# A change to a kernel

A Trainium2 kernel in raw Bass. Each change is traced through the code before it is run; then its result is given, and at the end why.

## The inputs

From the reference program:

~~~python
kernel_name = 'mk_gps_d2_gnn_r8_07d691'
~~~

The reference program's inputs, by name, type and shape:

~~~text
x: float32 [2000, 256]
src: int32 [64000]
dst: int32 [64000]
edge_attr_128: float32 [64000, 128]
edge_attr_16: float32 [64000, 16]
edge_attr_4: float32 [64000, 4]
edge_weight: float32 [64000]
L0_gnn_w1: float32 [256, 64]
L0_gnn_b1: float32 [64]
L0_gnn_kw1: float32 [128, 32]
L0_gnn_kb1: float32 [32]
L0_gnn_kw2: float32 [32, 4160]
L0_gnn_kb2: float32 [4160]
L0_gnn_w2: float32 [64, 256]
L0_gnn_b2: float32 [256]
L0_gnn_g_in: float32 [256]
L0_gnn_be_in: float32 [256]
L0_gnn_m_in: float32 [256]
L0_gnn_v_in: float32 [256]
L0_gnn_g_msg: float32 [64]
L0_gnn_be_msg: float32 [64]
L0_gnn_m_msg: float32 [64]
L0_gnn_v_msg: float32 [64]
L0_gnn_g_upd: float32 [64]
L0_gnn_be_upd: float32 [64]
L0_gnn_m_upd: float32 [64]
L0_gnn_v_upd: float32 [64]
L0_gnn_g_out: float32 [256]
L0_gnn_be_out: float32 [256]
L0_gnn_m_out: float32 [256]
L0_gnn_v_out: float32 [256]
L0_mix_w_qkv: float32 [256, 768]
L0_mix_b_qkv: float32 [768]
L0_mix_kln_g: float32 [32]
L0_mix_kln_b: float32 [32]
L0_mix_vln_g: float32 [32]
L0_mix_vln_b: float32 [32]
L0_mix_w1: float32 [256, 256]
L0_mix_b1: float32 [256]
L0_mix_w2: float32 [256, 256]
L0_mix_b2: float32 [256]
L0_ffn_weight: float32 [256, 256]
L0_ffn_bias: float32 [256]
L1_gnn_W_up0: float32 [64, 64]
L1_gnn_W_up1: float32 [64, 64]
L1_gnn_M1: float32 [16, 64]
L1_gnn_M2: float32 [64, 64]
L1_gnn_M3: float32 [64, 64]
L1_gnn_M4: float32 [64, 256]
L1_gnn_W_lin0: float32 [64, 64]
L1_gnn_W_lin1: float32 [64, 64]
L1_gnn_Wsc0: float32 [64, 64]
L1_gnn_Wsc1: float32 [64, 64]
L1_gnn_Wc0: float32 [64, 5]
L1_gnn_Wc1: float32 [64, 4]
L1_gnn_WB0: float32 [64, 64]
L1_gnn_WB1: float32 [64, 64]
L1_gnn_gamma0: float32 [64]
L1_gnn_beta0: float32 [64]
L1_gnn_gamma1: float32 [64]
L1_mix_Wqkv: float32 [1536, 256]
L1_mix_Wout: float32 [256, 512]
L1_mix_bout: float32 [256]
L1_ffn_attention_mask: float32 [8, 1, 1, 512]
L1_ffn_wr: float32 [256, 1]
L1_ffn_br: float32 [1]
L1_ffn_w1: float32 [256, 1024]
L1_ffn_b1: float32 [1024]
L1_ffn_w2: float32 [1024, 256]
L1_ffn_b2: float32 [256]
~~~

## The kernel

This version passes the check below. Parts that the changes do not touch are left out, as marked.

~~~python
from contextlib import ExitStack
import concourse.bass as bass
from concourse import mybir
F32 = mybir.dt.float32
I32 = mybir.dt.int32
ALU = mybir.AluOpType
ACT = mybir.ActivationFunctionType
AX = mybir.AxisListType
P = 128
N, D, E = 2000, 256, 64000
NT = (N + P - 1) // P
NPAD = NT * P
LAST = N - (NT - 1) * P
ET = E // P
WIN = 8
NW = N + WIN
H = 64
KH = 32
GR = 5
BODY = 2 * GR
ITERS = ET // BODY
NG = 2 * ITERS + 1
MP = 3 * (ITERS + 1)
GE = GR * P
NCH = 500
EPS = 1e-5
SMALL = 1720
NA = 7
ARENA = 32352
RING = 7744
SEL = N // 2 - 1
class Area:
    def __init__(self, tensor, start, end):
        self.tensor, self.at, self.end = tensor, start, end
    def take(self, n):
        a = self.at
        self.at += n
        assert self.at <= self.end, (self.at, self.end)
        return self.tensor[:, a:a + n]
def build(nc, A, out):
    ctx = ExitStack()
    with ctx:
        def sb(name, cols, dt=F32, parts=P):
            return ctx.enter_context(nc.sbuf_tensor(name, [parts, cols], dt))
        def sem(name):
            return ctx.enter_context(nc.semaphore(name))
        arena = sb("arena", ARENA)
        ring = sb("ring", RING)
        XT = sb("XT", 2 * NPAD)[:, :].rearrange("p (k n) -> p k n", k=2)
        src = sb("src", ET, I32)
        dstF = sb("dstF", ET)
        ewt = sb("ewt", ET + GR)
        LO = sb("LO", ET)
        base = sb("base", ET)
        dloc = sb("dloc", ET + GR)
        baseI = sb("baseI", ET, I32, 1)
        vacc = sb("vacc", NW)
        curI = sb("curI", 2 * GR, I32)
        small = sb("small", SMALL)
        npassI = sb("npassI", 2, I32, 1)
        ps = ctx.enter_context(nc.psum_tensor("ps", [P, 8, 512], F32))
        sm = Area(small, 0, SMALL)
        ident = sm.take(P)
        iota8 = sm.take(WIN)
# ... lines 65 to 99 left out
        def rows(off):
            return arena[:, off:off + NT * D].rearrange("p (t d) -> p t d", d=D)
        def cols(off, k=2):
            return arena[:, off:off + k * NPAD].rearrange("p (k n) -> p k n", k=k)
        YT = cols(0)
        ROW = rows(4096)
        YROW = rows(8192)
        LT = cols(12288)
        H1T = LT
        MT = arena[0:H, 16384:16384 + NPAD]
        KC = arena[:, 18432:18432 + NT * 512].rearrange("p (t g c) -> p t g c", t=NT, c=32)
        MROW = arena[:, 26624:26624 + NT * H].rearrange("p (t h) -> p t h", h=H)
        SQ = arena[:, 27648:28672].rearrange("p (b c) -> p b c", b=2)
# ... lines 113 to 119 left out
        VS = a1.take(NT * 16)
        r0 = Area(ring, 0, RING)
        MR = r0.take(BODY * (H + 1 + KH)).rearrange("p (s c) -> p s c", s=BODY)
        RM = r0.take(2 * GR * WIN * KH).rearrange("p (g t w q) -> p g t w q", g=2, t=GR, w=WIN)
        EA = r0.take(2 * GE).rearrange("p (g e) -> p g e", g=2)
        SW = r0.take(2 * GR * WIN).rearrange("p (g t w) -> p g t w", g=2, t=GR)
        W2S = sb("W2S", 16 * H)[:, :].rearrange("p (q j) -> p q j", q=16)
        wfT = sb("wfT", 512)[:, :].rearrange("p (k c) -> p k c", k=2)
        ru = r0.at
        U = ring[0:H, ru:ru + NPAD]
# ... lines 130 to 132 left out
        KVM = r0.take(2 * P).rearrange("p (g c) -> p g c", g=2)
        AM = r0.take(512).rearrange("p (g c) -> p g c", g=2)
        GM = r0.take(512).rearrange("p (g c) -> p g c", g=2)
# ... lines 136 to 150 left out
        m2 = a2.take(P)
        m3 = a2.take(P)
        m4 = a2.take(D)
        UPR = rows(26752)
# ... lines 155 to 162 left out
        a3 = Area(arena, 4096 + NA * NPAD, 26112)
        G1 = a3.take(BODY * D).rearrange("p (s c) -> p s c", s=BODY)
        PP = a3.take(BODY * 8 * H).rearrange("p (s b c) -> p s b c", s=BODY, b=8)
        a3b = Area(arena, 26752, ARENA)
        R1 = a3b.take(GE)
        R2 = a3b.take(GE)
        R3 = a3b.take(GE)
        RBF = a3b.take(GE * 2).rearrange("p (g e) -> p g e", g=2)
        S4 = a3b.take(2 * GR * 4 * WIN).rearrange("p (g t k w) -> p g t k w", g=2, t=GR, k=4)
        OH = a3b.take(2 * GR * WIN).rearrange("p (g t w) -> p g t w", g=2, t=GR)
        shv = a3b.take(ET * 4).rearrange("p (t k) -> p t k", k=4)
        AR = arena[:, 18432:22528].rearrange("p (t b c) -> p t b c", b=4, c=64)
        BR = arena[:, 4096:8192].rearrange("p (t b c) -> p t b c", b=4, c=64)
        TMP = [arena[:, 8192 + 1024 * i:9216 + 1024 * i].rearrange("p (t c) -> p t c", c=64) for i in range(4)]
        BT = cols(12320)
        OT = cols(18432)
        HT = cols(12320, 8)
        WB = arena[:, 28704:28704 + NPAD]
# ... lines 181 to 189 left out
        fw1 = ring[:, 0:2048].rearrange("p (k c) -> p k c", k=2)
        fw2 = r4.take(2048).rearrange("p (m c) -> p m c", m=8)
        OUTR = XT.rearrange("p k n -> p (k n)").rearrange("p (t d) -> p t d", d=D)
        junk = XT[:, 0, 0:N]
        mtab = nc.dram_tensor("mtab", [NPAD, H], F32, kind="Internal").ap()
        utab = nc.dram_tensor("utab", [NPAD, D], F32, kind="Internal").ap()
        lod = nc.dram_tensor("lod", [ET], F32, kind="Internal").ap()
        S = {n: sem(n) for n in (
# ... lines 198 to 203 left out
            "s_u", "s_ue", "s_o0", "s_w1", "s_ff", "s_up", "s_upr", "s_utab", "s_w4",
            "s_kv1", "s_k1c", "s_k1s", "s_v1r", "s_v1std", "s_v1n", "s_kvt1", "s_kvm1", "s_A1", "s_Am1", "s_G1", "s_Gm1",
            "s_y1", "s_xt3", "s_acc1", "s_mlp", "s_silu", "s_T", "s_prod", "s_seg1", "s_rmw1", "s_curI1", "s_oh",
# ... lines 207 to 210 left out
        gath = [sem(f"gath{k}") for k in range(BODY)]
# ... lines 212 to 215 left out
        NLOAD = {}
        def outer(slot):
            return ps[:, 2 + slot % GR, 0:P]
        def affine(slot):
            return ps[0:H + 1 + KH, 2 + slot % GR, P:P + WIN]
        def sums(T):
            return ps[:, 6 + T % 2, 0:NA * WIN].rearrange("p (h w) -> p h w", h=NA)
        def weights_of(T):
            return ps[:, 2 + T % 4, 0:D]
        def vload(eng):
            eng.wait_ge(S["s_npass"], 1)
            return eng.value_load(npassI[0:1, 0:1], min_val=1, max_val=N // WIN + 1)
        @block.sync
        def _(sp):
            def ld(dst, a, s):
                NLOAD[s] = NLOAD.get(s, 0) + 1
                return sp.dma_start(dst, a).then_inc(S[s], 16)
# ... lines 233 to 263 left out
            def load_ea(count, group, par):
                sp.wait_ge(S["s_er"], count)
                sp.dma_start(EA[:, par, :], A["eaT"][:, bass.ds(group * GE, GE)]).then_inc(eal[par], 16)
            with sp.Fori(0, npass) as j:
                sp.wait_ge(S["s_er"], j * NG + 2)
                sp.sem_inc(S["s_step"], 1)
# ... lines 270 to 273 left out
                sp.sem_inc(S["s_step"], 1)
# ... lines 275 to 280 left out
            for d_, n_ in ((wl.rearrange("p k c -> p (k c)"), "wl"), (bdb.rearrange("p k c -> p (k c)"), "bdb"),
# ... lines 282 to 284 left out
                ld(d_, A[n_], "s_w4")
            sp.wait_ge(S["s_upr"], 8)
            sp.dma_start(utab.rearrange("(t p) h -> p t h", p=P), UPR).then_inc(S["s_utab"], 16)
            sp.wait_ge(S["s_xt3"], 8)
            sp.wait_ge(S["s_utab"], 16)
            sp.dma_start(shv.rearrange("p t k -> p (t k)"), A["sh"]).then_inc(S["s_utab"], 16)
            ld(fw1.rearrange("p k c -> p (k c)"), A["fw1"], "s_w4")
            with sp.Fori(0, npass) as j:
                sp.wait_ge(S["s_mlp"], j * MP + 6)
                sp.sem_inc(S["s_step"], 1)
                with sp.Fori(0, (ITERS + 2) // 2) as i:
                    for g in range(2):
                        sp.wait_ge(S["s_mlp"], j * MP + 3 * (2 * i + g) + 1)
                        sp.dma_start(RBF[0:32, g, :],
                                     A["rbf"][bass.ds((2 * i + g) * 32, 32), :]).then_inc(rbl[g], 16)
                sp.wait_ge(rbl[1], (j + 1) * ((ITERS + 2) // 2) * 16)
                sp.sem_inc(S["s_step"], 1)
            for t in range(NT):
# ... lines 303 to 307 left out
        def _(pool):
            npass = vload(pool)
            def gathers(j, i, table, width, ring_, done, used, copied):
                for h in range(2):
                    t0 = i * BODY + h * GR
                    pool.wait_ge(used, j * ET + t0 + GR)
                    pool.sem_inc(S["s_step"], 1)
                    pool.tensor_copy(curI[:, h * GR:(h + 1) * GR], src[:, bass.ds(t0, GR)]).then_inc(copied, 1)
                    pool.wait_ge(copied, j * 2 * ITERS + 2 * i + h + 1)
                    pool.sem_inc(S["s_step"], 1)
                    for k in range(GR):
                        slot = h * GR + k
                        pool.indirect_dma_start(ring_[:, slot, 0:width], None, table,
                                                bass.IndirectOffsetOnAxis(ap=curI[:, slot:slot + 1], axis=0)
                                                ).then_inc(done[slot], 16)
            pool.wait_ge(S["s_mtab"], 16)
            with pool.Fori(0, npass) as j:
                with pool.Fori(0, ITERS) as i:
                    gathers(j, i, mtab, H, MR, gath, S["s_seg"], S["s_curI"])
            pool.wait_ge(S["s_utab"], 32)
            pool.wait_ge(S["s_xt3"], 8)
            with pool.Fori(0, npass) as j:
                with pool.Fori(0, ITERS) as i:
                    gathers(j, i, utab, D, G1, gath, S["s_prod"], S["s_curI1"])
        @block.scalar
        def _(act):
            n = [0]
            def link(ins):
                n[0] += 1
                ins.then_inc(S["s_act"], 1)
                act.wait_ge(S["s_act"], n[0])
            def rows_and_std(v):
                if v:
                    for i in range(NT // 2):
                        act.wait_ge(rowT[v], i + 1)
                        act.activation(ROW[:, 2 * i:2 * i + 2, :].rearrange("p t d -> p (t d)"),
                                       ps[:, 4 + i % 4, :], ACT.Copy).then_inc(row[v], 1)
                act.wait_ge(lnvar[v], 1)
                act.activation(std, var, ACT.Sqrt).then_inc(lnstd[v], 1)
            def cols_out(v):
                for i in range(NT // 2):
                    c, k = divmod(i, 2)
                    act.wait_ge(colT[v], i + 1)
                    act.activation(YT[:, k, 512 * c:512 * c + 512], ps[:, i % 4, :], ACT.Copy).then_inc(col[v], 1)
# ... lines 352 to 384 left out
            def relu(par, lead, free):
                act.wait_ge(S["s_er"], lead)
                act.wait_ge(S["s_seg"], free)
                act.activation(MR[:, par * GR:(par + 1) * GR, H + 1:],
                               ps[:, par, 0:GR * KH].rearrange("p (t q) -> p t q", t=GR),
                               ACT.Relu).then_inc(S["s_rready"], 1)
# ... lines 391 to 418 left out
            def silu(count, dst, free=None):
                act.wait_ge(S["s_mlp"], count + 6)
                if free is not None:
                    act.wait_ge(*free)
                act.activation(dst.rearrange("p (b e) -> p b e", b=2), ps[:, 0:2, 0:GE // 2],
                               ACT.Silu).then_inc(S["s_silu"], 1)
            mp = MP
            with act.Fori(0, npass) as j:
                silu(j * mp + 1, R1)
                silu(j * mp + 2, R2)
                silu(j * mp + 3, R3, (S["s_T"], j * ET + 1))
                with act.Fori(0, ITERS) as i:
                    silu(j * mp + 3 * i + 4, R1)
                    silu(j * mp + 3 * i + 5, R2)
                    silu(j * mp + 3 * i + 6, R3, (S["s_T"], j * ET + BODY * i + BODY + 1))
# ... lines 434 to 459 left out
        def _(pe):
            def to_rows(v):
                pe.wait_ge(xtd[v], 1)
                for i in range(NT // 2):
                    if i >= 4:
                        pe.wait_ge(row[v], i - 3)
                    for t in range(2):
                        for k in range(2):
                            tr = pe.transpose(ps[:, 4 + i % 4, t * D + k * P:t * D + (k + 1) * P],
                                              XT[:, k, (2 * i + t) * P:(2 * i + t + 1) * P], ident)
                    tr.then_inc(rowT[v], 1)
            def to_cols(v):
                for i in range(NT // 2):
                    c, k = divmod(i, 2)
                    pe.wait_ge(lny[v], 4 * c + 4)
                    if i >= 4:
                        pe.wait_ge(col[v], i - 3)
                    for t in range(4):
                        tr = pe.transpose(ps[:, i % 4, t * P:(t + 1) * P], YROW[:, 4 * c + t, k * P:(k + 1) * P], ident)
                    tr.then_inc(colT[v], 1)
# ... lines 480 to 551 left out
            pe.sem_inc(S["s_seg"], BODY)
            def edge_net(par, loaded, free):
                pe.wait_ge(eal[par], loaded)
                pe.wait_ge(S["s_rready"], free) if free is not None else None
                for t in range(GR):
                    r = ps[:, par, t * KH:(t + 1) * KH]
                    pe.matmul(r, ones[0:1, :], kb1r[0:1, 0:KH], start=True, stop=False)
                    mm = pe.matmul(r, EA[:, par, t * P:(t + 1) * P], kw1, start=False, stop=True)
                mm.then_inc(S["s_er"], 1)
            def segments(j, i, g):
                T = j * ET + i * BODY + g * GR
                pe.wait_ge(S["s_mask"], j * NG + 2 * i + g + 1)
                for t in range(GR):
                    slot = g * GR + t
                    pe.wait_ge(gath[slot], (j * ITERS + i + 1) * 16)
                    pe.wait_ge(S["s_rmw"], T + t + 1)
                    for h in range(2):
                        pe.matmul(outer(slot)[h * H:(h + 1) * H, :], MR[:, slot, 0:H],
                                  RM[:, g, t, :, h * 16:(h + 1) * 16], start=True, stop=True)
                    pe.matmul(affine(slot), MR[:, slot, :],
                              SW[:, g, t, :], start=True, stop=True).then_inc(S["s_seg"], 1)
# ... lines 573 to 649 left out
            for i in range(8):
# ... lines 651 to 653 left out
                for k in range(2):
                    mm = pe.matmul(ps[:, i % 4, :], GM1[:, k, o * P:(o + 1) * P], YT[:, k, 512 * c:512 * c + 512],
                                   start=(k == 0), stop=(k == 1))
                mm.then_inc(S["s_y1"], 1)
            pe.wait_ge(S["s_xt3"], 8)
            pe.wait_ge(S["s_utab"], 32)
            pe.wait_ge(S["s_acc1"], 1)
            pe.sem_inc(S["s_mlp"], 6)
            pe.sem_inc(S["s_T"], 1)
            pe.sem_inc(S["s_seg1"], BODY)
            def layer(w, src_, rows_, after):
                pe.wait_ge(*after)
                for b in range(2):
                    mm = pe.matmul(ps[:, b, 0:GE // 2], w[0:rows_, :], src_[0:rows_, b * (GE // 2):(b + 1) * (GE // 2)],
                                   start=True, stop=True)
                mm.then_inc(S["s_mlp"], 1)
            mp = MP
            def weights(j, i, u, k):
                if k == 0:
                    pe.wait_ge(S["s_silu"], j * mp + 3 * i + 3)
                pe.wait_ge(S["s_prod"], j * ET + i * BODY + k + BODY - 3)
                h = k // GR
                pe.matmul(weights_of(u * BODY + k), R3[h * H:(h + 1) * H, (k % GR) * P:(k % GR + 1) * P], m4[h * H:(h + 1) * H, :],
                          start=True, stop=True).then_inc(S["s_T"], 1)
            def segment(j, i, u, k):
                T = j * ET + i * BODY + k
                pe.wait_ge(S["s_prod"], T + BODY + 1)
                pe.wait_ge(S["s_rmw1"], T + 1)
                o = sums(u * BODY + k)
                S4k = S4[:, k // GR, k % GR, :, :]
                for pair, (a, y0, y1) in enumerate(((0, 0, 1), (1, 0, 1), (2, 1, 3), (4, 1, 4))):
                    mm = pe.matmul(o[:, a:a + y1 - y0, :], PP[:, k, 2 * pair:2 * pair + 2, :], S4k[:, y0:y1, :],
                                   start=True, stop=True)
                mm.then_inc(S["s_seg1"], 1)
            with pe.Fori(0, npass) as j:
                def first(par, n_loaded, c):
                    pe.wait_ge(rbl[par], n_loaded)
                    layer(m1, RBF[:, par, :], 32, (S["s_silu"], c))
                pe.wait_ge(rbl[0], (j * ((ITERS + 2) // 2) + 1) * 16)
                for b in range(2):
                    mm = pe.matmul(ps[:, b, 0:GE // 2], m1[0:32, :], RBF[0:32, 0, b * (GE // 2):(b + 1) * (GE // 2)],
                                   start=True, stop=True)
                mm.then_inc(S["s_mlp"], 1)
                layer(m2, R1, P, (S["s_silu"], j * mp + 1))
                layer(m3, R2, P, (S["s_silu"], j * mp + 2))
                with pe.Fori(0, ITERS // 2) as i2:
                    for u in range(2):
                        i = 2 * i2 + u
                        for k in range(BODY):
                            weights(j, i, u, k)
                            if k == 1:
                                first(1 - u, (j * ((ITERS + 2) // 2) + i2 + 1 + u) * 16, j * mp + 3 * i + 3)
                            if k == 4:
                                layer(m2, R1, P, (S["s_silu"], j * mp + 3 * i + 4))
                            if k == BODY - 1:
                                layer(m3, R2, P, (S["s_silu"], j * mp + 3 * i + 5))
                            if k >= 2:
                                segment(j, i, u, k - 2)
                        segment(j, i, u, BODY - 2)
                        segment(j, i, u, BODY - 1)
                pe.wait_ge(S["s_silu"], (j + 1) * mp)
                pe.wait_ge(rbl[1], (j + 1) * ((ITERS + 2) // 2) * 16)
            pe.wait_ge(S["s_base1"], 1)
            pe.wait_ge(S["s_w4"], 16 * NLOAD["s_w4"])
            for i in range(NT // 2):
                if i >= 4:
# ... lines 720 to 751 left out
            for c in range(4):
# ... lines 753 to 780 left out
        def _(dve):
            n = [0]
            def link(ins):
                n[0] += 1
                ins.then_inc(S["s_dve"], 1)
                dve.wait_ge(S["s_dve"], n[0])
# ... lines 787 to 806 left out
            dve.wait_ge(S["s_idx"], 32)
# ... lines 808 to 834 left out
            def centre(w, g, c):
                wv = w.rearrange("p (g c) -> p g c", c=c)
                m = wmean[0:w.shape[0], 0:g]
                link(dve.tensor_reduce(m, wv, AX.X, ALU.add))
                link(dve.tensor_scalar(m, m, 1.0 / c, None, ALU.mult))
                link(dve.tensor_tensor(wv, wv, m.unsqueeze(2).broadcast_to([w.shape[0], g, c]), ALU.subtract))
# ... lines 841 to 891 left out
            def windows(done):
                dve.tensor_tensor(dloc[:, 0:ET], dstF[:, :], base[:, :], ALU.subtract)
                dve.tensor_copy(baseI[:, :], base[0:1, :]).then_inc(S["s_oh"], 1)
                dve.wait_ge(S["s_oh"], done)
            def next_windows(done):
                dve.tensor_scalar(base[:, :], base[:, :], float(WIN), float(N), ALU.add,
                                  ALU.min).then_inc(S["s_oh"], 1)
                dve.wait_ge(S["s_oh"], done)
            def onehot(out_, t0, count, sem_):
                dve.tensor_tensor(out_, iota8.unsqueeze(1).broadcast_to([P, GR, WIN]),
                                  dloc[:, bass.ds(t0, GR)].unsqueeze(2).broadcast_to([P, GR, WIN]),
                                  ALU.is_equal).then_inc(sem_, 1)
                dve.wait_ge(sem_, count)
            dve.sem_inc(S["s_rmw"], GR)
            with dve.Fori(0, npass) as j:
# ... lines 907 to 925 left out
                def add(i, g):
                    for t in range(GR):
                        slot = g * GR + t
                        T = j * ET + i * BODY + slot
                        b = dve.value_load(baseI[0:1, bass.ds(i * BODY + slot, 1)], min_val=0, max_val=N)
                        dve.wait_ge(S["s_seg"], T + BODY + 1)
                        dve.wait_ge(S["s_rmw"], T + GR)
                        a = acc[:, bass.ds(b, WIN), :]
                        dve.tensor_tensor(a, a, outer(slot).rearrange("p (n q) -> p n q", q=16), ALU.add)
                        v = vacc[0:H + 1 + KH, bass.ds(b, WIN)]
                        dve.tensor_tensor(v, v, affine(slot), ALU.add).then_inc(S["s_rmw"], 1)
# ... lines 937 to 998 left out
            dve.memset(acc1, 0.0).then_inc(S["s_acc1"], 1)
            dve.wait_ge(S["s_acc1"], 1)
            link(dve.tensor_copy(base[:, :], LO[:, :]))
            dve.wait_ge(S["s_utab"], 32)
            dve.sem_inc(S["s_prod"], BODY)
            dve.sem_inc(S["s_rmw1"], 2)
            OHB = None
            with dve.Fori(0, npass) as j:
                per = 2 + 4 * ITERS
                b0 = npass * (2 + 2 * NG)
                windows(b0 + j * per + 1)
                dve.sem_inc(S["s_step"], 1)
                def scaled(i, g):
                    c = b0 + j * per + 1 + 2 * (2 * i + g)
                    t0 = i * BODY + g * GR
                    dve.wait_ge(S["s_seg1"], j * ET + (2 * i + g) * GR + GR)
                    onehot(OH[:, g, :, :], t0, c + 1, S["s_oh"])
                    dve.tensor_tensor(
                        S4[:, g, :, :, :], OH[:, g, :, :].unsqueeze(2).broadcast_to([P, GR, 4, WIN]),
                        shv[:, bass.ds(t0, GR), :].unsqueeze(3).broadcast_to([P, GR, 4, WIN]),
                        ALU.mult).then_inc(S["s_oh"], 1)
                    dve.wait_ge(S["s_oh"], c + 2)
                def products(i, u, slot):
                    T = j * ET + i * BODY + slot
                    dve.wait_ge(S["s_T"], T + 2)
                    dve.wait_ge(gath[slot], ((npass + j) * ITERS + i + 1) * 16)
                    dve.wait_ge(S["s_seg1"], T + 1)
                    tp = weights_of(u * BODY + slot).rearrange("p (b c) -> p b c", b=4)
                    x = G1[:, slot, :].rearrange("p (b c) -> p b c", b=4)
                    dve.tensor_tensor(PP[:, slot, 0:8:7, :], tp[:, 0:2, :], x[:, 0:1, :].broadcast_to([P, 2, H]), ALU.mult)
                    dve.tensor_tensor(PP[:, slot, 1:7, :].rearrange("p (a x) c -> p a x c", a=2),
                                      tp[:, 2:4, :].unsqueeze(2).broadcast_to([P, 2, 3, H]),
                                      x[:, 1:4, :].unsqueeze(1).broadcast_to([P, 2, 3, H]),
                                      ALU.mult).then_inc(S["s_prod"], 1)
                def add1(i, u, slot):
                    T = j * ET + i * BODY + slot
                    b = dve.value_load(baseI[0:1, bass.ds(i * BODY + slot, 1)], min_val=0, max_val=N)
                    dve.wait_ge(S["s_seg1"], T + BODY + 1)
                    dve.wait_ge(S["s_rmw1"], T + 2)
                    a = acc1[:, :, bass.ds(b, WIN)]
                    dve.tensor_tensor(a, a, sums(u * BODY + slot), ALU.add).then_inc(S["s_rmw1"], 1)
                with dve.Fori(0, ITERS // 2) as i2:
                    for T in range(2 * BODY):
                        u, slot = divmod(T, BODY)
                        i = 2 * i2 + u
                        if slot % GR == 0:
                            scaled(i, slot // GR)
                        products(i, u, slot)
                        if T >= 2:
                            add1(2 * i2 + (T - 2) // BODY, (T - 2) // BODY, (T - 2) % BODY)
                    for slot in range(BODY - 2, BODY):
                        add1(2 * i2 + 1, 1, slot)
                next_windows(b0 + j * per + per)
            dve.drain().then_inc(S["s_base1"], 1)
            dve.wait_ge(S["s_are"], 8)
            dve.wait_ge(S["s_w4"], 16 * NLOAD["s_w4"])
            A0 = AR[:, :, 0, :]
            t0, t1, t2, t3 = TMP
            def W(v):
                return wc[:, v, :].unsqueeze(1).broadcast_to([P, NT, 64])
            def tt(o, a, b, op):
                link(dve.tensor_tensor(o, a, b, op))
# ... lines 1061 to 1138 left out
def kernel(**inputs):
# ... lines 1140 to 1142 left out
    I = {k: np.asarray(v) for k, v in inputs.items()}
    perm = np.concatenate([np.arange(64)] + [64 + 3 * np.arange(64) + x for x in range(3)])
    def kt(a):
        k = a.shape[0] // 128
        return np.ascontiguousarray(a.reshape(k, 128, -1).transpose(1, 0, 2).reshape(128, -1))
    def colv(v):
        return np.ascontiguousarray(v.reshape(-1, 128).T)
    def pad64(v):
        return np.concatenate([v, np.zeros(64, np.float32)])
    def blocks(parts):
        a = np.zeros((128, 2, 128), np.float32)
        for n, b in enumerate(parts):
            r = 64 * (n % 2)
            a[r:r + 64, n // 2, r:r + 64] = b
        return a.reshape(128, 256)
    A = {}
# ... lines 1159 to 1161 left out
    A["src_l"] = np.ascontiguousarray(I["src"].reshape(ET, P).T)
# ... lines 1163 to 1165 left out
    A["sh"] = np.ascontiguousarray(I["edge_attr_4"].reshape(ET, P, 4).transpose(1, 0, 2).reshape(P, ET * 4))
# ... lines 1167 to 1173 left out
    A["iota8"] = np.tile(np.arange(WIN, dtype=np.float32), (128, 1))
# ... lines 1175 to 1196 left out
    A["kb1r"] = np.tile(g("kb1"), GR)[None]
# ... lines 1198 to 1209 left out
    A["gkv"] = np.tile(np.concatenate([np.tile(m("kln_g"), 8), np.tile(m("vln_g"), 8)]), (128, 1))
    A["bkv"] = np.tile(np.concatenate([np.tile(m("kln_b"), 8), np.tile(m("vln_b"), 8)]), (128, 1))
# ... lines 1212 to 1222 left out
    def two(w):
        a = np.zeros((2 * w.shape[0], 128), np.float32)
        a[:w.shape[0], :64] = w
        a[w.shape[0]:, 64:] = w
        return a
    A["m1"], A["m2"], A["m3"] = two(g1("M1")), two(g1("M2")), two(g1("M3"))
    A["m4"] = np.tile(g1("M4"), (2, 1))
    wl = np.zeros((2, 64, NA, 4, 64), np.float32)
    w0, w1 = g1("W_lin0"), g1("W_lin1")
    for half, h in ((0, 0), (0, 2), (1, 3), (0, 6)):
        wl[half, :, h, 0] = w0
    for half, h, c in ((1, 0, 1), (0, 1, 2), (1, 1, 3), (1, 4, 1), (1, 5, 2), (1, 6, 3)):
        wl[half, :, h, c] = w1
    A["wl"] = wl.reshape(128, NA * D)
    A["wc"] = np.tile(np.concatenate([g1("Wc0").T.reshape(-1), g1("Wc1").T.reshape(-1)]), (128, 1))
# ... lines 1238 to 1248 left out
    A["brc"] = np.tile(f("br"), (128, 1))
# ... lines 1250 to 1252 left out
    A["fb2"] = np.tile(f("b2")[perm], (128, 1))
    nc = _bacc.Bacc("TRN2", target_bir_lowering=False, num_devices=1)
    arrays, aps = {}, {}
    for name, a in A.items():
# ... lines 1257 to 1259 left out
        aps[name] = nc.dram_tensor("in_" + name, a.shape, mybir.dt.from_np(a.dtype), kind="ExternalInput").ap()
    out = nc.dram_tensor("out_0", (N, D), F32, kind="ExternalOutput").ap()
# ... lines 1262 to 1267 left out
~~~

## The check

Each version is built for the chip and then run in the instruction-level simulator with its race detector on. The run must end, and the outputs must be finite and agree with the reference within bounds. A version can fail by a data race, a semaphore race, a deadlock, NaN or inf, wrong values, a read of memory that it has not written, or a refusal by the build. The simulator fills memory that was never written with NaN and refuses most reads of bytes that still belong to an earlier tile. The race detector takes semaphore waits and drains, with what follows from them, as order. Queue order serves between TensorE's matmuls and transposes, except in the row-tile case below; on another engine it does not order a compute instruction's write after an earlier compute instruction's read, whatever the distance. It also counts as data races, when nothing orders them, two engines on one PSUM bank and 32-partition quadrant, reads included; two matmuls from different row tiles of one tiling mode into one bank and quadrant; and two Pool instructions in which different Q7 cores both read or both write the same 16 partitions, the cores being counted from each operand's start partition. A wait on an engine's compute instruction covers its earlier compute instructions. Most reads of SBUF or PSUM bytes last written under another tensor's name are refused, padding included.

## Change 1, to the kernel above

~~~diff
--- before.py
+++ after.py
@@ -3,6 +3,7 @@
 from concourse import mybir
 F32 = mybir.dt.float32
 I32 = mybir.dt.int32
+F32R = mybir.dt.float32r
 ALU = mybir.AluOpType
 ACT = mybir.ActivationFunctionType
 AX = mybir.AxisListType
@@ -21,12 +22,16 @@
 ITERS = ET // BODY
 NG = 2 * ITERS + 1
 MP = 3 * (ITERS + 1)
+SPL = 2 * ITERS + 1
+ET2 = ET + 2
+AHEAD = 2
+HIGH = -4096
 GE = GR * P
 NCH = 500
 EPS = 1e-5
 SMALL = 1720
 NA = 7
-ARENA = 32352
+ARENA = 32256
 RING = 7744
 SEL = N // 2 - 1
 class Area:
@@ -47,17 +52,22 @@
         arena = sb("arena", ARENA)
         ring = sb("ring", RING)
         XT = sb("XT", 2 * NPAD)[:, :].rearrange("p (k n) -> p k n", k=2)
-        src = sb("src", ET, I32)
+        src = sb("src", ET + GR, I32)
         dstF = sb("dstF", ET)
         ewt = sb("ewt", ET + GR)
         LO = sb("LO", ET)
         base = sb("base", ET)
         dloc = sb("dloc", ET + GR)
-        baseI = sb("baseI", ET, I32, 1)
+        baseI = sb("baseI", AHEAD + ET, I32, 1)
         vacc = sb("vacc", NW)
         curI = sb("curI", 2 * GR, I32)
         small = sb("small", SMALL)
         npassI = sb("npassI", 2, I32, 1)
+        with ExitStack() as first:
+            W2S = first.enter_context(nc.sbuf_tensor("W2S", [P, 16 * H], F32))[:, :].rearrange("p (q j) -> p q j", q=16)
+            wfT = first.enter_context(nc.sbuf_tensor("wfT", [P, 512], F32))[:, :].rearrange("p (k c) -> p k c", k=2)
+        RS = sb("RS", 2 * GE, F32R)[:, :].rearrange("p (h e) -> p h e", h=2)
+        m4s = sb("m4s", 2 * D, F32R)[:, :].rearrange("p (h c) -> p h c", h=2)
         ps = ctx.enter_context(nc.psum_tensor("ps", [P, 8, 512], F32))
         sm = Area(small, 0, SMALL)
         ident = sm.take(P)
@@ -123,8 +133,6 @@
         RM = r0.take(2 * GR * WIN * KH).rearrange("p (g t w q) -> p g t w q", g=2, t=GR, w=WIN)
         EA = r0.take(2 * GE).rearrange("p (g e) -> p g e", g=2)
         SW = r0.take(2 * GR * WIN).rearrange("p (g t w) -> p g t w", g=2, t=GR)
-        W2S = sb("W2S", 16 * H)[:, :].rearrange("p (q j) -> p q j", q=16)
-        wfT = sb("wfT", 512)[:, :].rearrange("p (k c) -> p k c", k=2)
         ru = r0.at
         U = ring[0:H, ru:ru + NPAD]
         gkv = r0.take(512)
@@ -162,15 +170,18 @@
         acc1 = arena[:, 4096:4096 + NA * NPAD].rearrange("p (h n) -> p h n", h=NA)
         a3 = Area(arena, 4096 + NA * NPAD, 26112)
         G1 = a3.take(BODY * D).rearrange("p (s c) -> p s c", s=BODY)
-        PP = a3.take(BODY * 8 * H).rearrange("p (s b c) -> p s b c", s=BODY, b=8)
+        PP = a3.take(BODY * 6 * H).rearrange("p (s b c) -> p s b c", s=BODY, b=6)
         a3b = Area(arena, 26752, ARENA)
         R1 = a3b.take(GE)
         R2 = a3b.take(GE)
         R3 = a3b.take(GE)
         RBF = a3b.take(GE * 2).rearrange("p (g e) -> p g e", g=2)
-        S4 = a3b.take(2 * GR * 4 * WIN).rearrange("p (g t k w) -> p g t k w", g=2, t=GR, k=4)
-        OH = a3b.take(2 * GR * WIN).rearrange("p (g t w) -> p g t w", g=2, t=GR)
-        shv = a3b.take(ET * 4).rearrange("p (t k) -> p t k", k=4)
+        S5 = a3b.take(2 * GR * 5 * WIN).rearrange("p (g t k w) -> p g t k w", g=2, t=GR, k=5)
+        XS = a3b.take(GR * 3 * H).rearrange("p (t x c) -> p t x c", t=GR, x=3)
+        XU = a3b.take(2 * GR * H).rearrange("p (g t c) -> p g t c", g=2, t=GR)
+        r3 = Area(ring, 0, 2432)
+        shv = r3.take((ET + GR) * 4).rearrange("p (t k) -> p t k", k=4)
+        UP12 = ring[:, RING - GE:]
         AR = arena[:, 18432:22528].rearrange("p (t b c) -> p t b c", b=4, c=64)
         BR = arena[:, 4096:8192].rearrange("p (t b c) -> p t b c", b=4, c=64)
         TMP = [arena[:, 8192 + 1024 * i:9216 + 1024 * i].rearrange("p (t c) -> p t c", c=64) for i in range(4)]
@@ -201,9 +212,9 @@
             "s_G", "s_Gm", "s_bv", "s_bvm", "s_h1", "s_h1e", "s_mo", "s_xt0",
             "s_acc0p",
             "s_er", "s_rready", "s_mask", "s_seg", "s_rmw", "s_curI", "s_step", "s_base",
-            "s_u", "s_ue", "s_o0", "s_w1", "s_ff", "s_up", "s_upr", "s_utab", "s_w4",
+            "s_u", "s_ue", "s_o0", "s_w1", "s_ff", "s_up", "s_upr", "s_utab", "s_w4", "s_fw1",
             "s_kv1", "s_k1c", "s_k1s", "s_v1r", "s_v1std", "s_v1n", "s_kvt1", "s_kvm1", "s_A1", "s_Am1", "s_G1", "s_Gm1",
-            "s_y1", "s_xt3", "s_acc1", "s_mlp", "s_silu", "s_T", "s_prod", "s_seg1", "s_rmw1", "s_curI1", "s_oh",
+            "s_y1", "s_xt3", "s_acc1", "s_mlp", "s_silu", "s_T", "s_prod", "s_seg1", "s_rmw1", "s_curI1", "s_oh", "s_pass1", "s_split", "s_half",
             "s_ar", "s_are", "s_b", "s_bt", "s_bte", "s_o", "s_oe", "s_nr", "s_nre", "s_nvar", "s_nstd",
             "s_wb", "s_wbe", "s_wct", "s_wcol", "s_hh", "s_he", "s_yy", "s_out", "s_store", "s_base1")}
         lnr = [[sem(f"{w}{n}") for n in range(4)] for w in ("rowT", "row", "lnvar", "lnstd", "lny", "colT", "col", "xt")]
@@ -288,7 +299,6 @@
             sp.wait_ge(S["s_xt3"], 8)
             sp.wait_ge(S["s_utab"], 16)
             sp.dma_start(shv.rearrange("p t k -> p (t k)"), A["sh"]).then_inc(S["s_utab"], 16)
-            ld(fw1.rearrange("p k c -> p (k c)"), A["fw1"], "s_w4")
             with sp.Fori(0, npass) as j:
                 sp.wait_ge(S["s_mlp"], j * MP + 6)
                 sp.sem_inc(S["s_step"], 1)
@@ -299,6 +309,8 @@
                                      A["rbf"][bass.ds((2 * i + g) * 32, 32), :]).then_inc(rbl[g], 16)
                 sp.wait_ge(rbl[1], (j + 1) * ((ITERS + 2) // 2) * 16)
                 sp.sem_inc(S["s_step"], 1)
+            sp.wait_ge(S["s_base1"], 1)
+            ld(fw1.rearrange("p k c -> p (k c)"), A["fw1"], "s_fw1")
             for t in range(NT):
                 sp.wait_ge(S["s_out"], t + 1)
                 n = P if t < NT - 1 else LAST
@@ -307,28 +319,32 @@
         @block.gpsimd
         def _(pool):
             npass = vload(pool)
-            def gathers(j, i, table, width, ring_, done, used, copied):
-                for h in range(2):
-                    t0 = i * BODY + h * GR
-                    pool.wait_ge(used, j * ET + t0 + GR)
-                    pool.sem_inc(S["s_step"], 1)
-                    pool.tensor_copy(curI[:, h * GR:(h + 1) * GR], src[:, bass.ds(t0, GR)]).then_inc(copied, 1)
-                    pool.wait_ge(copied, j * 2 * ITERS + 2 * i + h + 1)
-                    pool.sem_inc(S["s_step"], 1)
-                    for k in range(GR):
-                        slot = h * GR + k
-                        pool.indirect_dma_start(ring_[:, slot, 0:width], None, table,
-                                                bass.IndirectOffsetOnAxis(ap=curI[:, slot:slot + 1], axis=0)
-                                                ).then_inc(done[slot], 16)
+            def gather_group(free, n, t0, h, table, width, ring_, used, copied):
+                pool.wait_ge(used, free)
+                pool.sem_inc(S["s_step"], 1)
+                pool.tensor_copy(curI[:, h * GR:(h + 1) * GR], src[:, bass.ds(t0, GR)]).then_inc(copied, 1)
+                pool.wait_ge(copied, n)
+                pool.sem_inc(S["s_step"], 1)
+                for slot in range(h * GR, (h + 1) * GR):
+                    pool.indirect_dma_start(ring_[:, slot, 0:width], None, table,
+                                            bass.IndirectOffsetOnAxis(ap=curI[:, slot:slot + 1], axis=0)
+                                            ).then_inc(gath[slot], 16)
             pool.wait_ge(S["s_mtab"], 16)
             with pool.Fori(0, npass) as j:
                 with pool.Fori(0, ITERS) as i:
-                    gathers(j, i, mtab, H, MR, gath, S["s_seg"], S["s_curI"])
+                    for h in range(2):
+                        gather_group(j * ET + i * BODY + (h + 1) * GR, j * 2 * ITERS + 2 * i + h + 1,
+                                     i * BODY + h * GR, h, mtab, H, MR, S["s_seg"], S["s_curI"])
             pool.wait_ge(S["s_utab"], 32)
             pool.wait_ge(S["s_xt3"], 8)
             with pool.Fori(0, npass) as j:
+                pool.wait_ge(S["s_pass1"], j + 1)
+                pool.sem_inc(S["s_step"], 1)
                 with pool.Fori(0, ITERS) as i:
-                    gathers(j, i, utab, D, G1, gath, S["s_prod"], S["s_curI1"])
+                    for h in range(2):
+                        gather_group(j * ET + i * BODY + (h + 1) * GR, j * NG + 2 * i + h + 1, i * BODY + h * GR, h,
+                                     utab, D, G1, S["s_prod"], S["s_curI1"])
+                gather_group((j + 1) * ET + GR, (j + 1) * NG, ET, 0, utab, D, G1, S["s_prod"], S["s_curI1"])
         @block.scalar
         def _(act):
             n = [0]
@@ -426,11 +442,11 @@
             with act.Fori(0, npass) as j:
                 silu(j * mp + 1, R1)
                 silu(j * mp + 2, R2)
-                silu(j * mp + 3, R3, (S["s_T"], j * ET + 1))
+                silu(j * mp + 3, R3, (S["s_split"], j * SPL + 1))
                 with act.Fori(0, ITERS) as i:
                     silu(j * mp + 3 * i + 4, R1)
                     silu(j * mp + 3 * i + 5, R2)
-                    silu(j * mp + 3 * i + 6, R3, (S["s_T"], j * ET + BODY * i + BODY + 1))
+                    silu(j * mp + 3 * i + 6, R3, (S["s_split"], j * SPL + 2 * i + 3))
             for i in range(NT // 2):
                 act.wait_ge(S["s_ar"], i + 1)
                 act.activation(AR[:, 2 * i:2 * i + 2, :, :].rearrange("p t b c -> p (t b c)"), ps[:, 4 + i % 4, :],
@@ -659,7 +675,7 @@
             pe.wait_ge(S["s_utab"], 32)
             pe.wait_ge(S["s_acc1"], 1)
             pe.sem_inc(S["s_mlp"], 6)
-            pe.sem_inc(S["s_T"], 1)
+            pe.sem_inc(S["s_T"], BODY)
             pe.sem_inc(S["s_seg1"], BODY)
             def layer(w, src_, rows_, after):
                 pe.wait_ge(*after)
@@ -668,21 +684,23 @@
                                    start=True, stop=True)
                 mm.then_inc(S["s_mlp"], 1)
             mp = MP
-            def weights(j, i, u, k):
-                if k == 0:
-                    pe.wait_ge(S["s_silu"], j * mp + 3 * i + 3)
+            def weights(j, i, k):
+                h = k // GR % 2
+                if k % GR == 0:
+                    pe.wait_ge(S["s_split"], j * SPL + 2 * i + k // GR + 2)
                 pe.wait_ge(S["s_prod"], j * ET + i * BODY + k + BODY - 3)
-                h = k // GR
-                pe.matmul(weights_of(u * BODY + k), R3[h * H:(h + 1) * H, (k % GR) * P:(k % GR + 1) * P], m4[h * H:(h + 1) * H, :],
-                          start=True, stop=True).then_inc(S["s_T"], 1)
+                for m in range(2):
+                    mm = pe.matmul(weights_of(k), RS[:, h, (k % GR) * P:(k % GR + 1) * P], m4s[:, m, :],
+                                   start=(m == 0), stop=(m == 1))
+                mm.then_inc(S["s_T"], 1)
             def segment(j, i, u, k):
                 T = j * ET + i * BODY + k
                 pe.wait_ge(S["s_prod"], T + BODY + 1)
-                pe.wait_ge(S["s_rmw1"], T + 1)
+                pe.wait_ge(S["s_rmw1"], j * (ET + AHEAD) + i * BODY + k + 2)
                 o = sums(u * BODY + k)
-                S4k = S4[:, k // GR, k % GR, :, :]
-                for pair, (a, y0, y1) in enumerate(((0, 0, 1), (1, 0, 1), (2, 1, 3), (4, 1, 4))):
-                    mm = pe.matmul(o[:, a:a + y1 - y0, :], PP[:, k, 2 * pair:2 * pair + 2, :], S4k[:, y0:y1, :],
+                S5k = S5[:, k // GR, k % GR, :, :]
+                for pair, (a, y0, y1) in enumerate(((0, 1, 5), (4, 1, 2), (5, 0, 2))):
+                    mm = pe.matmul(o[:, a:a + y1 - y0, :], PP[:, k, 2 * pair:2 * pair + 2, :], S5k[:, y0:y1, :],
                                    start=True, stop=True)
                 mm.then_inc(S["s_seg1"], 1)
             with pe.Fori(0, npass) as j:
@@ -696,21 +714,20 @@
                 mm.then_inc(S["s_mlp"], 1)
                 layer(m2, R1, P, (S["s_silu"], j * mp + 1))
                 layer(m3, R2, P, (S["s_silu"], j * mp + 2))
+                for k in range(AHEAD):
+                    weights(j, 0, k)
                 with pe.Fori(0, ITERS // 2) as i2:
                     for u in range(2):
                         i = 2 * i2 + u
                         for k in range(BODY):
-                            weights(j, i, u, k)
-                            if k == 1:
+                            if k == 0:
                                 first(1 - u, (j * ((ITERS + 2) // 2) + i2 + 1 + u) * 16, j * mp + 3 * i + 3)
+                            if k == 2:
+                                layer(m2, R1, P, (S["s_silu"], j * mp + 3 * i + 4))
                             if k == 4:
-                                layer(m2, R1, P, (S["s_silu"], j * mp + 3 * i + 4))
-                            if k == BODY - 1:
                                 layer(m3, R2, P, (S["s_silu"], j * mp + 3 * i + 5))
-                            if k >= 2:
-                                segment(j, i, u, k - 2)
-                        segment(j, i, u, BODY - 2)
-                        segment(j, i, u, BODY - 1)
+                            weights(j, 2 * i2, u * BODY + k + AHEAD)
+                            segment(j, i, u, k)
                 pe.wait_ge(S["s_silu"], (j + 1) * mp)
                 pe.wait_ge(rbl[1], (j + 1) * ((ITERS + 2) // 2) * 16)
             pe.wait_ge(S["s_base1"], 1)
@@ -749,6 +766,7 @@
             to_rows(3)
             to_cols(3)
             pe.wait_ge(row[3], 8)
+            pe.wait_ge(S["s_fw1"], 16)
             for c in range(4):
                 pe.wait_ge(col[3], 2 * c + 2)
                 for k in range(2):
@@ -804,6 +822,7 @@
             dve.memset(vacc[:, :], 0.0)
             dve.memset(ewt[:, ET:], 0.0)
             dve.memset(dloc[:, ET:], -1.0)
+            dve.memset(baseI[:, 0:AHEAD], 0)
             dve.wait_ge(S["s_idx"], 32)
             dve.tensor_copy(dstF[:, :], dstI)
             link(dve.tensor_copy(dr, drI))
@@ -891,7 +910,7 @@
             npass = vload(dve)
             def windows(done):
                 dve.tensor_tensor(dloc[:, 0:ET], dstF[:, :], base[:, :], ALU.subtract)
-                dve.tensor_copy(baseI[:, :], base[0:1, :]).then_inc(S["s_oh"], 1)
+                dve.tensor_copy(baseI[:, AHEAD:], base[0:1, :]).then_inc(S["s_oh"], 1)
                 dve.wait_ge(S["s_oh"], done)
             def next_windows(done):
                 dve.tensor_scalar(base[:, :], base[:, :], float(WIN), float(N), ALU.add,
@@ -927,7 +946,7 @@
                     for t in range(GR):
                         slot = g * GR + t
                         T = j * ET + i * BODY + slot
-                        b = dve.value_load(baseI[0:1, bass.ds(i * BODY + slot, 1)], min_val=0, max_val=N)
+                        b = dve.value_load(baseI[0:1, bass.ds(AHEAD + i * BODY + slot, 1)], min_val=0, max_val=N)
                         dve.wait_ge(S["s_seg"], T + BODY + 1)
                         dve.wait_ge(S["s_rmw"], T + GR)
                         a = acc[:, bass.ds(b, WIN), :]
@@ -1001,53 +1020,99 @@
             link(dve.tensor_copy(base[:, :], LO[:, :]))
             dve.wait_ge(S["s_utab"], 32)
             dve.sem_inc(S["s_prod"], BODY)
-            dve.sem_inc(S["s_rmw1"], 2)
-            OHB = None
+            dve.sem_inc(S["s_rmw1"], 1)
+            dve.sem_inc(S["s_split"], 1)
+            def upper(dst, a):
+                return dve.tensor_scalar(dst.bitcast(I32), a.bitcast(I32), HIGH, None, ALU.bitwise_and)
+            link(upper(UP12[:, 0:D], m4))
+            link(dve.tensor_tensor(m4s[:, 1, :], m4, UP12[:, 0:D], ALU.subtract))
+            link(dve.tensor_copy(m4s[:, 0, :], UP12[:, 0:D]))
             with dve.Fori(0, npass) as j:
-                per = 2 + 4 * ITERS
+                per = 2 + 5 * NG
                 b0 = npass * (2 + 2 * NG)
+                dve.memset(ps[:, 6:8, 0:NA * WIN], 0.0)
                 windows(b0 + j * per + 1)
-                dve.sem_inc(S["s_step"], 1)
-                def scaled(i, g):
-                    c = b0 + j * per + 1 + 2 * (2 * i + g)
+                dve.sem_inc(S["s_pass1"], 1)
+                def split_half(c, h):
+                    if h == 0:
+                        dve.wait_ge(S["s_silu"], j * MP + 3 * c + 3)
+                        upper(UP12, R3).then_inc(S["s_half"], 1)
+                    dve.wait_ge(S["s_half"], j * (ITERS + 1) + c + 1)
+                    dve.wait_ge(S["s_T"], j * ET2 + c * BODY + GR * (h + 1))
+                    hi, lo = slice(h * H, (h + 1) * H), slice((1 - h) * H, (2 - h) * H)
+                    dve.tensor_copy(RS[hi, h, :], UP12[hi, :])
+                    dve.tensor_tensor(RS[lo, h, :], R3[hi, :], UP12[hi, :],
+                                      ALU.subtract).then_inc(S["s_split"], 1)
+                def prepare(i, g, step):
+                    c = b0 + j * per + 1 + 5 * (2 * i + g)
                     t0 = i * BODY + g * GR
-                    dve.wait_ge(S["s_seg1"], j * ET + (2 * i + g) * GR + GR)
-                    onehot(OH[:, g, :, :], t0, c + 1, S["s_oh"])
-                    dve.tensor_tensor(
-                        S4[:, g, :, :, :], OH[:, g, :, :].unsqueeze(2).broadcast_to([P, GR, 4, WIN]),
-                        shv[:, bass.ds(t0, GR), :].unsqueeze(3).broadcast_to([P, GR, 4, WIN]),
-                        ALU.mult).then_inc(S["s_oh"], 1)
-                    dve.wait_ge(S["s_oh"], c + 2)
+                    i, g = i + g // 2, g % 2
+                    if step == 0:
+                        dve.wait_ge(S["s_seg1"], j * ET + t0 + GR)
+                        dve.tensor_tensor(S5[:, g, :, 0, :], iota8.unsqueeze(1).broadcast_to([P, GR, WIN]),
+                                          dloc[:, bass.ds(t0, GR)].unsqueeze(2).broadcast_to([P, GR, WIN]),
+                                          ALU.is_equal).then_inc(S["s_oh"], 1)
+                    elif step == 1:
+                        dve.wait_ge(S["s_oh"], c + 1)
+                        dve.tensor_tensor(
+                            S5[:, g, :, 1:5, :], S5[:, g, :, 0:1, :].broadcast_to([P, GR, 4, WIN]),
+                            shv[:, bass.ds(t0, GR), :].unsqueeze(3).broadcast_to([P, GR, 4, WIN]),
+                            ALU.mult).then_inc(S["s_oh"], 1)
+                    elif step == 2:
+                        for slot in range(g * GR, (g + 1) * GR):
+                            dve.wait_ge(gath[slot], (npass * ITERS + j * (ITERS + 1 - g) + i + 1) * 16)
+                        dve.tensor_tensor(
+                            XS, G1[:, g * GR:(g + 1) * GR, H:].rearrange("p t (x c) -> p t x c", x=3),
+                            shv[:, bass.ds(t0, GR), 1:4].unsqueeze(3).broadcast_to([P, GR, 3, H]),
+                            ALU.mult).then_inc(S["s_oh"], 1)
+                    else:
+                        dve.wait_ge(S["s_oh"], c + step)
+                        dve.tensor_tensor(XU[:, g, :, :], XS[:, :, 0, :] if step == 3 else XU[:, g, :, :],
+                                          XS[:, :, step - 2, :], ALU.add).then_inc(S["s_oh"], 1)
                 def products(i, u, slot):
                     T = j * ET + i * BODY + slot
-                    dve.wait_ge(S["s_T"], T + 2)
-                    dve.wait_ge(gath[slot], ((npass + j) * ITERS + i + 1) * 16)
+                    if slot % GR == 0:
+                        dve.wait_ge(S["s_oh"], b0 + j * per + 1 + 5 * (2 * i + slot // GR + 1))
+                    dve.wait_ge(S["s_T"], j * ET2 + i * BODY + slot + BODY + 1)
                     dve.wait_ge(S["s_seg1"], T + 1)
                     tp = weights_of(u * BODY + slot).rearrange("p (b c) -> p b c", b=4)
                     x = G1[:, slot, :].rearrange("p (b c) -> p b c", b=4)
-                    dve.tensor_tensor(PP[:, slot, 0:8:7, :], tp[:, 0:2, :], x[:, 0:1, :].broadcast_to([P, 2, H]), ALU.mult)
-                    dve.tensor_tensor(PP[:, slot, 1:7, :].rearrange("p (a x) c -> p a x c", a=2),
-                                      tp[:, 2:4, :].unsqueeze(2).broadcast_to([P, 2, 3, H]),
-                                      x[:, 1:4, :].unsqueeze(1).broadcast_to([P, 2, 3, H]),
+                    dve.tensor_tensor(PP[:, slot, 0:2, :], tp[:, 0:2, :], x[:, 0:1, :].broadcast_to([P, 2, H]), ALU.mult)
+                    dve.tensor_tensor(PP[:, slot, 2:5, :], tp[:, 2:3, :].broadcast_to([P, 3, H]), x[:, 1:4, :], ALU.mult)
+                    dve.tensor_tensor(PP[:, slot, 5, :], tp[:, 3, :], XU[:, slot // GR, slot % GR, :],
                                       ALU.mult).then_inc(S["s_prod"], 1)
-                def add1(i, u, slot):
-                    T = j * ET + i * BODY + slot
-                    b = dve.value_load(baseI[0:1, bass.ds(i * BODY + slot, 1)], min_val=0, max_val=N)
-                    dve.wait_ge(S["s_seg1"], T + BODY + 1)
-                    dve.wait_ge(S["s_rmw1"], T + 2)
+                def add1(i, T):
+                    n = i * BODY + T
+                    b = dve.value_load(baseI[0:1, bass.ds(n, 1)], min_val=0, max_val=N)
+                    dve.wait_ge(S["s_seg1"], j * ET + n - AHEAD + BODY + 1)
+                    dve.wait_ge(S["s_rmw1"], j * (ET + AHEAD) + n + 1)
                     a = acc1[:, :, bass.ds(b, WIN)]
-                    dve.tensor_tensor(a, a, sums(u * BODY + slot), ALU.add).then_inc(S["s_rmw1"], 1)
+                    dve.tensor_tensor(a, a, sums(T), ALU.add).then_inc(S["s_rmw1"], 1)
+                split_half(0, 0)
+                for step in range(5):
+                    prepare(0, 0, step)
                 with dve.Fori(0, ITERS // 2) as i2:
                     for T in range(2 * BODY):
                         u, slot = divmod(T, BODY)
                         i = 2 * i2 + u
-                        if slot % GR == 0:
-                            scaled(i, slot // GR)
+                        g, pos = divmod(slot, GR)
+                        if pos == 4:
+                            prepare(i, g + 1, 3)
                         products(i, u, slot)
-                        if T >= 2:
-                            add1(2 * i2 + (T - 2) // BODY, (T - 2) // BODY, (T - 2) % BODY)
-                    for slot in range(BODY - 2, BODY):
-                        add1(2 * i2 + 1, 1, slot)
+                        if pos == 4:
+                            prepare(i, g + 1, 4)
+                        add1(2 * i2, T)
+                        if slot == 0:
+                            split_half(i, 1)
+                        if slot == 6:
+                            split_half(i + 1, 0)
+                        if pos == 2:
+                            prepare(i, g + 1, 0)
+                        if pos == 3:
+                            prepare(i, g + 1, 1)
+                            prepare(i, g + 1, 2)
+                for T in range(AHEAD):
+                    add1(ITERS, T)
                 next_windows(b0 + j * per + per)
             dve.drain().then_inc(S["s_base1"], 1)
             dve.wait_ge(S["s_are"], 8)
@@ -1159,11 +1224,13 @@
     x = I["x"][:, perm]
     A["x"] = np.ascontiguousarray(x)
     A["xT"] = np.ascontiguousarray(x.T)
-    A["src_l"] = np.ascontiguousarray(I["src"].reshape(ET, P).T)
+    A["src_l"] = np.zeros((P, ET + GR), np.int32)
+    A["src_l"][:, :ET] = I["src"].reshape(ET, P).T
     A["dst_l"] = np.ascontiguousarray(I["dst"].reshape(ET, P).T)
     A["dst_r"] = np.ascontiguousarray(I["dst"].reshape(125, 4 * P))
     A["ew"] = np.ascontiguousarray(I["edge_weight"].reshape(ET, P).T)
-    A["sh"] = np.ascontiguousarray(I["edge_attr_4"].reshape(ET, P, 4).transpose(1, 0, 2).reshape(P, ET * 4))
+    A["sh"] = np.zeros((P, (ET + GR) * 4), np.float32)
+    A["sh"][:, :ET * 4] = I["edge_attr_4"].reshape(ET, P, 4).transpose(1, 0, 2).reshape(P, ET * 4)
     ea = np.zeros((P, (2 * ITERS + 2) * GE), np.float32)
     ea[:, :E] = I["edge_attr_128"].T
     A["eaT"] = ea
@@ -1229,9 +1296,9 @@
     A["m4"] = np.tile(g1("M4"), (2, 1))
     wl = np.zeros((2, 64, NA, 4, 64), np.float32)
     w0, w1 = g1("W_lin0"), g1("W_lin1")
-    for half, h in ((0, 0), (0, 2), (1, 3), (0, 6)):
+    for half, h in ((0, 0), (1, 5)):
         wl[half, :, h, 0] = w0
-    for half, h, c in ((1, 0, 1), (0, 1, 2), (1, 1, 3), (1, 4, 1), (1, 5, 2), (1, 6, 3)):
+    for half, h, c in ((1, 1, 1), (1, 2, 2), (1, 3, 3), (0, 4, 1), (1, 4, 2), (0, 6, 3)):
         wl[half, :, h, c] = w1
     A["wl"] = wl.reshape(128, NA * D)
     A["wc"] = np.tile(np.concatenate([g1("Wc0").T.reshape(-1), g1("Wc1").T.reshape(-1)]), (128, 1))
~~~

### Trace

1. The diff in order.
 - Constants: `SPL` 101, `ET2` 502, `AHEAD` 2, `HIGH` -4096; `ARENA` 32256.
 - `src` 505 columns and `baseI` 502. `W2S`/`wfT` move to an early-closed stack; `RS`, `m4s` (F32R) follow.
 - `PP` has 6 blocks; `S5`, `XS`, `XU` are new; `shv` moves to ring 0:2020; `UP12` is ring 7104:7744.
 - Semaphores `s_fw1`, `s_pass1`, `s_split`, `s_half`; the `fw1` load moves after `s_base1`.
 - Pool gathers gain an extra group per pass. ACT waits on `s_split`.
 - PE: `s_T` seeded 10, split weights two tiles ahead, three segment matmuls.
 - DVE: memset of banks 6 and 7, `split_half`, `prepare`, new `products` and `add1`. Host: padding and `wl`.

2. Space. Columns: 32256+7744+4096+505+500+505+500+500+505+502+2008+10+1720+2+1280+512 = 53145. Rounding each tensor to 32 bytes adds 47, giving 53192 columns or 212768 bytes. The usable 208 KiB is 212992, so 224 bytes remain, among printed tensors. `a3` ends at 18432+2560+3840 = 24832, under 26112. `a3b` takes 1920+1280+400+960+640 = 5200 and ends at 31952, under 32256.

3. Do `RS`/`m4s` damage or misread `W2S`/`wfT`? They cover the same bytes and 256 columns beyond. DVE writes them only after `s_utab` reaches 32, which follows `s_xt3` at 8, when layer 1 attention is done. Both halves of `RS[:, h, :]` are written (`hi` by copy, `lo` by subtraction) before `s_split`, and both `m4s` planes before use. The old weights' readers are not printed (kernel, partly left out).

4. Ring. `shv` occupies 0:2020, inside the old `fw1` range, and is loaded after the same waits. The new `fw1` load waits on `s_base1`, which a DVE drain raises after the last `shv` read; PE waits `s_fw1` at 16. `NLOAD["s_w4"]` drops by one automatically. The extent of `r4` against `UP12` lies in left-out lines.

5. The arithmetic of the new weights. `UP12` keeps the top bits of R3. The contraction over 128 partitions adds high and low parts against the duplicated rows of `m4`, and the second matmul adds the low part of `m4`. The sum is the full product. Both operands are F32R and written as F32R; K=128, N=256, one bank, start then accumulate. `R3[hi]` and `UP12[hi]` start on the same partition, so the two-input quadrant warning does not apply. The AND is on int32 views, which the Trainium skill's DVE operand page describes as raw-bit mode.

6. Products against `wl`. PP0=t0·x0, PP1=t1·x0, PP2..4=t2·x1..3, PP5=t3·Σx·sh. S5 is onehot, then times sh0..3. Pair 0 writes h0..3 with sh0..3: (0,0) scalar, (1,1..3) vector. Pair 1 writes h4 with sh0: components 1 and 2. Pair 2 writes h5 (plain) and h6 (sh0): (1,5) is the dot product to `w0`, (0,6,3) is component 3. Every old term appears once.

7. `s_split`. Seed 1; chunk c half h makes it 2c+h+2. PE at k=0 of chunk 0 waits 2, k=5 waits 3, k=20 from i=0 waits 6 = chunk 2 half 0. ACT overwrites R3 for chunk i+1 at 2i+3, when both halves of chunk i are split. The pass total is 100+1 = `SPL`.

8. Is `RS` overwritten under PE? `s_T` after tile n is n+11. Chunk 1 half 0 waits 15, tile 4 done; chunk 1 half 1 waits 20, tile 9 done. At a pass start the wait is j·502+5, which leaves tiles 500 and 501 of the previous pass, readers of half 0, uncovered by that count. However `split_half(0,0)` first waits `s_silu` at j·MP+3. That silu needs layer m3 of the new pass, issued by PE behind tiles 500 and 501, and a wait on a PE instruction covers its earlier ones. This closes it.

9. `UP12` write after read on DVE: the next `upper` waits a silu that itself waited for `s_split` of the last reader. `s_half` counts 51 per pass, matching `ITERS + 1`.

10. Accumulation. `s_rmw1` seed 1; `add1` n waits n+1 and makes n+2. Segment n waits n+2, so the add that read tile n-2 from the same bank is finished. Add 0 waits `s_seg1` at 9 and add 1 at 10, met by the seed 10; both read zeros from the memset and add at `baseI[0:2]` = 0. Add 2 waits 11, segment 0. The last, n=501, waits 510 = tile 499. Bank parity holds as 20 and 500 are even. The pass total is 502.

11. Memset of banks 6 and 7. `windows` waits `s_oh` from an instruction behind it, ordering it before the adds. PE's first segment needs `s_prod` at 11, raised later. The previous pass's adds are covered by `next_windows`' wait, and its segments by `s_seg1`. In pass 0, `s_utab` 32 follows the earlier evacuations.

12. `prepare`. Five increments per group, 101 groups, plus two: 507 = `per`. Step 1 of a group waits for its step 0, past the previous group's step 4, so XS is free before step 2. Step 0 waits `s_seg1` t0+5, tile t0-6, whose product also read XU of that parity, and whose segment read S5. At t0=500 it reads `dloc` -1, `shv` zeros and G1 from the extra gather.

13. Gathers. Slots 0–4 get 51 per pass, slots 5–9 get 50; the wait uses `ITERS + 1 - g`. For i=49, g=2 it becomes i=50, g=0: 51. The extra group waits `s_prod` j·500+505, tile 494. `s_pass1` orders the next pass's refill of G1 and `curI` behind step 2's wait and read.

14. Deadlock run. DVE T=0 needs weights 0, which need split 2 from the prologue. PE k=3 (tile 5) needs split 3, raised after T=0. PE k=8 (tile 10) needs split 4, raised at DVE T=6, which needs tile 6 (PE k=4), segment 4 and silu 6; m3 is issued at k=4 before weights 6, and its R3 write needs split 3. DVE T=8 needs slots 0–4 of chunk 1, gathered at `s_prod` 15, tile 4. The last trip: tile 500 at k=18 needs chunk 50, split at T=16 from silu 153 = `MP`. No cycle.

15. PSUM banks: weights n waits product n-4 (`s_prod` n+7), so the four banks 2–5 rotate safely; layers use 0 and 1 behind silu waits. PP is reused at `s_seg1` T+1, tile T-10.

16. Does DVE have `m4` loaded? Its load's wait is in left-out lines; PE relied on earlier waits that reach DVE through `s_y1`. Unresolved but plausible.

17. Weighing. No printed fault was found. The riskiest new access is the pass-boundary overwrite of `RS`, closed by the `s_silu` wait in `split_half`. Residual doubt lies in `UP12` against `r4`, the `m4` load and builder handling of F32R and the integer immediate. The forecast is a pass.

Verdict before the run: it passes the check (chance of passing: 80 in 100).

### Result

The version passed the check.

## Why change 1 passed

A near version was refused by the build:

~~~text
AssertionError: ran out of SBUF while allocating tensor m4s (dt.float32r[128, 512]); need 2048B, have 1728B (base=227616, top=229344)
  line 1329, in kernel: build(nc, aps, out)
  line 70, in build: m4s = sb("m4s", 2 * D, F32R)[:, :].rearrange("p (h c) -> p h c", h=2)
  line 49, in sb: return ctx.enter_context(nc.sbuf_tensor(name, [parts, cols], dt))
~~~

From that version to this one:

~~~diff
--- before.py
+++ after.py
@@ -32,5 +32,5 @@
 SMALL = 1720
 NA = 7
-ARENA = 32352
+ARENA = 32256
 RING = 7744
 SEL = N // 2 - 1
@@ -1297,7 +1297,7 @@
     wl = np.zeros((2, 64, NA, 4, 64), np.float32)
     w0, w1 = g1("W_lin0"), g1("W_lin1")
-    for half, h in ((0, 0), (1, 6)):
+    for half, h in ((0, 0), (1, 5)):
         wl[half, :, h, 0] = w0
-    for half, h, c in ((1, 1, 1), (1, 2, 2), (1, 3, 3), (0, 4, 1), (1, 4, 2), (0, 5, 3)):
+    for half, h, c in ((1, 1, 1), (1, 2, 2), (1, 3, 3), (0, 4, 1), (1, 4, 2), (0, 6, 3)):
         wl[half, :, h, c] = w1
     A["wl"] = wl.reshape(128, NA * D)
~~~

The easiest thing to break was space. The near run stopped at `m4s`: "need 2048B, have 1728B", 320 bytes short. That version differs in `ARENA = 32352`. The passing line `ARENA = 32256` frees 96 columns, 384 bytes, so `m4s` ends at 229280, 64 bytes under the printed top 229344. The cut is safe for the printed views: `a3b` now ends at column 31952. `W2S` and `wfT` sit in `with ExitStack() as first:`, so `RS` and `m4s` can start in their bytes.

The near version also differs in `wl`. The segment matmul `(5, 0, 2)` on blocks 4 and 5 makes sum 5 plain and sum 6 scaled by sh0. Hence `(1, 5)` takes the dot product to `w0` and `(0, 6, 3)` takes the third component. The near version's `(1, 6)` and `(0, 5, 3)` would by the code have given wrong values, but the refusal came first: not run.

At a pass boundary, `s_T` alone leaves tiles 500 and 501 uncovered. `dve.wait_ge(S["s_silu"], j * MP + 3 * c + 3)` covers them, since that silu follows a PE layer issued after them. The rule on earlier instructions comes from the check's description, the limit from the message.

On a chip. No chip run of this version is shown, and a pass in the simulator leaves that open.

The trace in hindsight. Steps 6 and 8 carried the forecast; step 2 reached the right side of the space limit with a wrong margin. False in step 2: "so 224 bytes remain". Its sum of 212768 bytes recounts, but the message's base and top give 229344 - (227616 - 384 + 2048) = 64 bytes; 212832 bytes were available, not 212992. Steps 3, 4 and 16 rested on left-out lines: the old weights' readers, the extent of `r4`, and the `m4` load wait. The pass shows no checker fault there, and that the build takes the F32R operands and the integer immediate.

To carry over. When a change adds SBUF tensors near the limit, add up the bytes with padding and treat a margin of a few hundred bytes as unproved. When it reorders accumulator blocks, match each block and scale to its row of the final weight.
